# A change to a kernel

A Trainium2 kernel in raw Bass. Each change is traced through the code before it is run; then its result is given, and at the end why.

## The inputs

The reference program's inputs, by name, type and shape:

~~~text
L0_attn_a_hidden_states: float32 [1, 1024, 256]
L0_attn_a_Wq_a: float32 [256, 192]
L0_attn_a_q_norm_w: float32 [192]
L0_attn_a_Wq_b: float32 [192, 3072]
L0_attn_a_Wk_rope: float32 [256, 64]
L0_attn_a_Wkv_a: float32 [256, 64]
L0_attn_a_kv_norm_w: float32 [64]
L0_attn_a_Wkv_b: float32 [64, 4096]
L0_attn_a_Wo: float32 [2048, 256]
L0_attn_b_W_q: float32 [256, 256]
L0_attn_b_W_k: float32 [256, 256]
L0_attn_b_W_v: float32 [256, 256]
L0_attn_b_W_o: float32 [256, 256]
L0_ffn_gate_w: float32 [8, 256]
L0_ffn_w1: float32 [8, 256, 352]
L0_ffn_w2: float32 [8, 176, 256]
L0_ffn_sw1: float32 [176, 256]
L0_ffn_sw2: float32 [176, 256]
L0_ffn_sw3: float32 [256, 176]
L1_attn_a_w_qkv: float32 [256, 768]
L1_attn_a_w_out: float32 [256, 256]
L1_attn_b_Wu: float32 [256, 256]
L1_attn_b_bu: float32 [256]
L1_attn_b_Wv: float32 [256, 256]
L1_attn_b_bv: float32 [256]
L1_attn_b_Wg1: float32 [64, 256]
L1_attn_b_bg1: float32 [64]
L1_attn_b_Wg2: float32 [256, 64]
L1_attn_b_bg2: float32 [256]
L1_attn_b_conv_w: float32 [256, 1, 3]
L1_attn_b_conv_b: float32 [256]
L1_ffn_W1: float32 [1024, 256]
L1_ffn_W2: float32 [256, 1024]
L1_ffn_W3: float32 [1024, 256]
~~~

## The kernel

This version passes the check below. Parts that the changes do not touch are left out, as marked.

~~~python
from contextlib import ExitStack
import concourse.bass as bass
from concourse import mybir
ALU = mybir.AluOpType
ACT = mybir.ActivationFunctionType
AX = mybir.AxisListType.X
F32 = mybir.dt.float32
F32R = mybir.dt.float32r
BF16 = mybir.dt.bfloat16
P = 128
T, D = 1024, 256
NT = T // P
KD = D // P
LN_EPS = 1e-5
H = 16
NP = H // 2
# ... lines 17 to 29 left out
NFF = FF // P
# ... lines 31 to 39 left out
    def sem(self, name):
        return self.ctx.enter_context(self.nc.semaphore(f"{self.tag}_{name}"))
# ... lines 42 to 53 left out
def has_next(i):
    return not (isinstance(i, int) and i >= NT - 1)
# ... lines 56 to 161 left out
def latent_projections(nc, g, dram):
    with ExitStack() as ctx:
# ... lines 164 to 177 left out
        qat0 = b.sb("qat0", [P, P])
        qat1 = b.sb("qat1", [QR1, P])
# ... lines 180 to 185 left out
        ps_t = b.ps("ps_t", [P, 512])
# ... lines 187 to 218 left out
        def _(sp):
# ... lines 220 to 224 left out
            with sp.Fori(1, NP) as p:
                load(p, False)
        @block.tensor
        def _(pe):
            def step(i, one, two, three, four, least):
# ... lines 230 to 243 left out
                if three:
# ... lines 245 to 250 left out
                    pe.transpose(ps_t[:, 0:P], qa[:, 0:P], g.ident[:])
                    pe.transpose(ps_t[0:QR1, P:2 * P], qa[:, P:QL], g.ident[:])
                    pe.transpose(ps_t[:, 2 * P:3 * P], kck[:, 0:2, :], g.ident[:])
                    pe.transpose(ps_t[:, 3 * P:4 * P], kck[:, 1:3, :], g.ident[:]).then_inc(lat_t_done, 1)
# ... lines 255 to 273 left out
                if three:
# ... lines 275 to 281 left out
                    for n in range(2):
                        pe.matmul(ps_r[:, n, :], qat0[:], g.wr0[:, n * 512:(n + 1) * 512], start=True, stop=False)
                        mm = pe.matmul(ps_r[:, n, :], qat1[:], g.wr1[:, n * 512:(n + 1) * 512], start=False, stop=True)
                    mm.then_inc(rope_mm, 1)
                if four:
# ... lines 287 to 290 left out
                    for c in range(NP):
# ... lines 292 to 297 left out
        def _(act):
            def step(i, one, two, three, four, least):
# ... lines 300 to 309 left out
                if three:
# ... lines 311 to 315 left out
                    act.activation(qat0[:], ps_t[:, 0:P], ACT.Copy).then_inc(lat_evac, 1)
                    act.activation(qat1[:], ps_t[0:QR1, P:2 * P], ACT.Copy).then_inc(lat_evac, 1)
                    act.activation(g.kt_h[:, :, ds(t * P, P)], ps_t[:, 2 * P:4 * P].rearrange("p (a c) -> p a c", a=2),
                                   ACT.Copy).then_inc(lat_evac, 1)
                if two:
                    t = i - 1
                    if least == 1:
                        act.wait_ge(g.loaded_wr, 16 * 5)
                        act.activation(g.wr0, g.wr0, ACT.Copy, scale=g.qnw0[:, 0:1]).then_inc(wr_scaled, 1)
                        act.activation(g.wr1, g.wr1, ACT.Copy, scale=g.qnw1[:, 0:1]).then_inc(wr_scaled, 1)
                    act.wait_ge(w_done, t + 1)
                    act.activation(g.wq[:, ds(t, 1), 0:P].squeeze(1), ps_w[:, 0:P], ACT.Copy,
                                   scale=g.qnw0[:, 0:1]).then_inc(w_evac, 1)
                    act.activation(g.wq[0:QR1, ds(t, 1), P:2 * P].squeeze(1), ps_w[0:QR1, P:2 * P], ACT.Copy,
                                   scale=g.qnw1[:, 0:1]).then_inc(w_evac, 1)
                    act.activation(g.wvo[:, ds(t, 1), :].squeeze(1), ps_w[:, 2 * P:512], ACT.Copy,
                                   scale=g.kvw[:, 0:1]).then_inc(w_evac, 1)
                if one:
# ... lines 334 to 336 left out
                    act.activation(xt_h[:], ps_x[:, 0:KD * P], ACT.Copy).then_inc(xt_hi, 1)
                if two:
                    t = i - 1
                    act.wait_ge(kr_done, t + 1)
                    act.activation(kck[:, 2, :], kck[:, 0, :], ACT.Copy).then_inc(key_copied, 1)
                if three:
# ... lines 343 to 346 left out
                    act.activation(rot, ps_r[:].rearrange("p a (h c) -> p (a h) c", c=DR),
                                   ACT.Copy).then_inc(rot_copied, 1)
                if four:
                    t = i - 3
                    act.wait_ge(qr_t_done, t + 1)
                    act.activation(g.qrt[:, 0:4, ds(t * P, P)], ps_q[:, 0, :].rearrange("p (a c) -> p a c", a=4),
                                   ACT.Copy).then_inc(qr_evac, 1)
            act.wait_ge(g.loaded_wa, 16)
            act.activation(wa_h[:], g.wa[:], ACT.Copy).then_inc(wa_split, 1)
            staged(4, act, step)
        @block.vector
        def _(v):
            def step(i, one, two, three, four, least):
# ... lines 360 to 401 left out
                if three:
                    t = i - 2
                    v.wait_ge(lat_evac, 3 * t + 3)
                    v.tensor_tensor(g.kt_l[:, :, ds(t * P, P)], ps_t[:, 2 * P:4 * P].rearrange("p (a c) -> p a c", a=2),
# ... lines 406 to 428 left out
        def _(pool):
            pool.wait_ge(g.neg_half_set, 1)
            def step(i, one, two, three, four, least):
# ... lines 432 to 441 left out
                if three:
                    t = i - 2
                    pool.wait_ge(lat_evac, 3 * t + 2)
                    pool.tensor_copy(g.qat0[:, ds(t * P, P)], qat0[:]).then_inc(qat_kept, 1)
                    pool.tensor_copy(g.qat1[:, ds(t * P, P)], qat1[:]).then_inc(qat_kept, 1)
# ... lines 447 to 461 left out
            pool.tensor_scalar(g.kvw_s[:], g.kvw[:], float((DN + DR) ** -0.5), None, ALU.mult).then_inc(g.kvw_scaled, 1)
class CausalHeads:
    UNITS = [(head, block) for head in range(2) for block in range(NT // 4)]
    NU = len(UNITS)
# ... lines 466 to 468 left out
    SLOTS_S, SLOTS_T = 2, 3
# ... lines 470 to 472 left out
    def __init__(self, b, g, width, space=None):
# ... lines 474 to 478 left out
        assert [blk for _, blk in self.UNITS] == [0, 1, 0, 1]
        self.NS, self.NTR = self.s_off[-1], self.t_off[-1]
        assert self.NS % self.SLOTS_S == 0 and self.NTR % self.SLOTS_T == 0
        rows = self.t_off[2]
# ... lines 483 to 489 left out
        self.ps_s = b.ps("ps_s", [P, self.SLOTS_S, 512])
        self.ps_t = b.ps("ps_t", [P, self.SLOTS_T, 512])
# ... lines 492 to 498 left out
        self.exp_done = b.sem("exp_done")
        self.value_done = b.sem("value_done")
        self.u_read = b.sem("u_read")
    def score_jobs(self, n, s, u, has_next):
# ... lines 503 to 512 left out
        return [((k + 0.2) / len(found) * self.AHEAD,) + job for k, job in enumerate(found)]
    def make_ones(self, v):
        v.tensor_scalar(self.ones[:], self.g.ident[:], 0.0, 1.0, ALU.mult, ALU.add).then_inc(self.ones_done, 1)
    def scores(self, pe, n, s, u, i, product, first):
        head = self.UNITS[u][0]
        q, k0, k1 = self.S_JOBS[u][i]
        job = self.s_off[u] + i
        if not (first and job < self.SLOTS_S):
            pe.wait_ge(self.max_done, self.NS * n + job - self.SLOTS_S + 1)
        out = self.ps_s[:, job % self.SLOTS_S, 0:(k1 - k0) * P]
# ... lines 523 to 528 left out
    def transposed(self, pe, n, s, u, i, product_t, first):
        head, blk = self.UNITS[u]
        k, q0 = self.T_JOBS[u][i]
        job = self.t_off[u] + i
        if i == 0:
            pe.wait_ge(self.diag_done, self.NU * n + u + 1)
        if not (first and job < self.SLOTS_T):
            pe.wait_ge(self.exp_done, self.NTR * n + job - self.SLOTS_T + 1)
        out = self.ps_t[:, job % self.SLOTS_T, (q0 - 4 * blk) * P:4 * P]
# ... lines 538 to 543 left out
    def values(self, pe, n, s, u, j, value, first):
        head, blk = self.UNITS[u]
# ... lines 546 to 548 left out
        pe.wait_ge(self.exp_done, self.NTR * n + self.t_off[u] + q + 1)
# ... lines 550 to 554 left out
    def tensor_step(self, pe, n, s, u, product, product_t, value, has_prev, has_next, first, extra=None):
# ... lines 556 to 558 left out
        jobs += [(job[0], 0, k) for k, job in enumerate(scores)]
# ... lines 560 to 573 left out
    def exponential(self, act, n, u, i, first):
        blk = self.UNITS[u][1]
        k, q0 = self.T_JOBS[u][i]
        job = self.t_off[u] + i
        if i == 0 and not (first and u < 2):
            act.wait_ge(self.value_done, self.NU * n + u - 1)
        act.wait_ge(self.trans_done, self.NTR * n + job + 1)
        cols = slice((q0 - 4 * blk) * P, 4 * P)
        act.activation(self.p[:, self.p_row[u] + k, cols], self.ps_t[:, job % self.SLOTS_T, cols],
                       ACT.Exp).then_inc(self.exp_done, 1)
    def maxima(self, v, n, u, first, part="all"):
        early = self.EARLY if self.UNITS[u][1] else 0
        start = early if part == "rest" else 0
        head, blk = self.UNITS[u]
# ... lines 588 to 592 left out
        for i, (q, k0, k1) in enumerate(self.S_JOBS[u]):
            if i < start or (part == "early" and i >= early):
                continue
            job = self.s_off[u] + i
            j = q - 4 * blk
            out = self.part[:, j, k0 // 4:k0 // 4 + 1] if halves else self.negmax[:, u % 2, j:j + 1]
            v.wait_ge(self.scores_done, self.NS * n + job + 1)
            v.tensor_reduce(out, self.ps_s[:, job % self.SLOTS_S, 0:(k1 - k0) * P], AX, ALU.max,
# ... lines 601 to 614 left out
        head, blk = self.UNITS[u]
# ... lines 616 to 630 left out
class NarrowHeads(CausalHeads):
# ... lines 632 to 642 left out
    def values(self, pe, n, s, u, j, value, first):
        head, blk = self.UNITS[u]
        if j == 0 and not (first and u < 2):
            pe.wait_ge(self.u_read, self.NU * n + u - 1)
        for k in range(j * (blk + 1), (j + 1) * (blk + 1)):
            q0 = self.T_JOBS[u][k][1] - 4 * blk
            pe.wait_ge(self.exp_done, self.NTR * n + self.t_off[u] + k + 1)
# ... lines 650 to 653 left out
    def transpose_back(self, pe, n, blk, first):
        pe.wait_ge(self.u_read, self.NU * n + 2 + blk + 1)
        if not (first and blk == 0):
            pe.wait_ge(self.back_read, 2 * n + blk)
        for q in range(4):
            mm = pe.transpose(self.ps_o[:, q, :], self.ot[:, blk, q * P:(q + 1) * P], self.g.ident[:])
        mm.then_inc(self.back_done, 1)
    def keep(self, act, n, u, first):
        head, blk = self.UNITS[u]
        rows = slice(head * self.WIDE, head * self.WIDE + self.width)
        act.wait_ge(self.value_done, self.NU * n + u + 1)
        if not first:
            act.wait_ge(self.back_done, 2 * n - 1 + blk)
        act.activation(self.ot[rows, blk, :], self.ps_u[rows, u % 2, :], ACT.Copy).then_inc(self.u_read, 1)
    def result(self, v, n, blk, out):
        v.wait_ge(self.back_done, 2 * n + blk + 1)
        v.tensor_copy(out(n, 4 * blk), self.ps_o[:].rearrange("p q (h c) -> p q h c", h=2)[:, :, :, 0:self.width]
                      ).then_inc(self.back_read, 1)
    def vector_step(self, v, n, u, out, has_prev, has_next, first):
        for ahead, part in ((1, "rest"), (2, "early")):
            w = u + ahead
            if w < self.NU:
                if part == "rest" or self.UNITS[w][1]:
                    self.maxima(v, n, w, first, part)
            elif has_next and (part == "rest" or self.UNITS[w - self.NU][1]):
                self.maxima(v, n + 1, w - self.NU, False, part)
        if u < 2 and has_prev:
            self.result(v, n - 1, u, out)
def double_pairs(eng, body):
    for s in range(2):
        body(s, s, s == 0, False)
    with eng.Fori(1, NP // 2 - 1) as j:
        for s in range(2):
            body(2 * j + s, s, False, False)
    for s in range(2):
        body(NP - 2 + s, s, False, s == 1)
class LatentTiles:
    TILES = [(head, q) for head in range(2) for q in range(NT)]
    NTL = len(TILES)
    GROUPS = [[(k, min(k + 4, q + 1)) for k in range(0, q + 1, 4)] for _, q in TILES]
    NU = NTL // 2
# ... lines 695 to 719 stand in the diff
    def slot(self, s, job):
        return (s + job) % self.SLOTS_T
    def tile_turned(self, n, i, last):
        return self.count(n, self.group_job[last, i, len(self.GROUPS[i]) - 1])
    def row(self, u):
        return (u % 2) * 6
def latent_heads(nc, g, dram):
    lt = LatentTiles()
    NTL, NG, NU = lt.NTL, lt.NG, lt.NU
    with ExitStack() as ctx:
        b = Bufs(nc, ctx, "a2")
        wq0 = b.sb("wq0", [P, P])
        wq1 = b.sb("wq1", [QR1, P])
        q_h = b.sb("q_h", [P, 2, 2, T], F32R)
        q_l = b.sb("q_l", [P, 2, 2, T], F32R)
        p = g.space[:, 0:lt.SLOTS_P * T].rearrange("p (s c) -> p s c", s=lt.SLOTS_P)
        pt_h = b.sb("pt_h", [P, lt.ROWS, 2 * P], F32R)
        pt_l = b.sb("pt_l", [P, lt.ROWS, 2 * P], F32R)
        v3 = b.sb("v3", [P, NT, 3, KL], F32R)
        after_p = lt.SLOTS_P * T
        u_corr = g.space[:, after_p:after_p + 4 * P].rearrange("p (s c) -> p s c", s=2)
        g.den = g.space[:, after_p + 4 * P:after_p + 4 * P + T]
        waiter = g.space[0:1, after_p + 4 * P + T:after_p + 5 * P + T].rearrange("p (s c) -> p s c", s=2)
        negmax = b.sb("negmax", [P, lt.SLOTS_P])
        rows_out = nc.dram_tensor("a2_rows", (NP, 2 * T), F32).ap()
        after_w = after_p + 5 * P + T
        wsum = g.space[:, after_w:after_w + 2 * NTL].rearrange("p (s i) -> p s i", s=2)
        rows_s = g.space[0:NTL, after_w + 2 * NTL:after_w + 2 * NTL + P]
        ps_s = b.ps("ps_s", [P, 2, 2, 512])
        ps_t = b.ps("ps_t", [P, lt.SLOTS_T, 512])
        ps_u = b.ps("ps_u", [P, 2, 512])
        wq_loaded = b.sem("wq_loaded")
        q_hi = b.sem("q_hi")
        rope_hi = b.sem("rope_hi")
        rope_lo = b.sem("rope_lo")
        v_split = b.sem("v_split")
        scores_done = b.sem("scores_done")
        max_done = b.sem("max_done")
        exp_done = b.sem("exp_done")
        divided_done = b.sem("divided_done")
# ... lines 760 to 765 stand in the diff
        u_kept = b.sem("u_kept")
        block = ctx.enter_context(nc.Block())
        HALVES = (slice(0, KL), slice(KL, P))
        @block.sync
        def _(sp):
            def load(n):
                sp.dma_start(wq0[:], g.wq[:, ds(n, 1), 0:P].squeeze(1)).then_inc(wq_loaded, 16)
                sp.dma_start(wq1[:], g.wq[0:QR1, ds(n, 1), P:2 * P].squeeze(1)).then_inc(wq_loaded, 16)
            def spread(n, first, last):
                sp.wait_ge(slot_free, lt.count(n, lt.sums_job[last]))
                if not first:
                    sp.wait_ge(divided_done, n)
                sp.dma_start(rows_out[ds(n, 1)].squeeze(0).rearrange("(i p) -> i p", p=P), rows_s).then_inc(rows_stored, 16)
                sp.wait_ge(rows_stored, 16 * n + 16)
                for head, rows in enumerate(HALVES):
                    sp.dma_start(g.den[rows, :], rows_out[ds(n, 1), head * T:(head + 1) * T].broadcast_to([KL, T])
# ... lines 782 to 788 stand in the diff
            sp.wait_ge(turned, lt.AHEAD)
            load(1)
            double_pairs(sp, pair)
        @block.tensor
        def _(pe):
            def scores(n, s, i, first):
# ... lines 795 to 800 stand in the diff
                    own = k1 == q + 1
                    split3(pe, out, (q_h[:, s, head, rows], q_l[:, s, head, rows]),
                           (g.kt_h[:, head, keys], g.kt_l[:, head, keys]), True, not own)
                    if own:
                        pe.matmul(out[:, (q - k0) * P:(q - k0 + 1) * P], g.ident_b[:], g.causal[:],
                                  start=False, stop=True).then_inc(scores_done, 1)
            def turn(n, s, i, last):
                pe.wait_ge(exp_done, NTL * n + i + 1)
                for j, (k0, k1) in enumerate(lt.GROUPS[i]):
                    job = lt.group_job[last, i, j]
                    pe.wait_ge(slot_free, lt.count(n, job) - lt.SLOTS_T)
                    for k in range(k0, k1):
                        mm = pe.transpose(ps_t[:, lt.slot(s, job), (k - k0) * P:(k - k0 + 1) * P],
                                          p[:, i % lt.SLOTS_P, k * P:(k + 1) * P], g.ident[:])
                    mm.then_inc(turned, 1)
            def turn_sums(n, s, last):
                job = lt.sums_job[last]
                pe.wait_ge(slot_free, lt.count(n, job) - lt.SLOTS_T)
                pe.transpose(ps_t[0:NTL, lt.slot(s, job), 0:P], wsum[:, s, :], g.ident[:]).then_inc(turned, 1)
            def values(n, u, first, last):
                head, q = lt.TILES[2 * u]
                pe.wait_ge(turned_hi, NG * n + lt.g_off[2 * u + 2])
                pe.wait_ge(slot_free, lt.tile_turned(n, 2 * u + 1, last))
                if not (first and u < 2):
                    pe.wait_ge(u_kept, NU * n + u - 1)
                for k in range(q + 2):
                    cols = slice(0 if k <= q else P, 2 * P)
                    for part in (pt_h, pt_l):
# ... lines 829 to 847 stand in the diff
                    if i % 2 == 0:
                        if i > 0:
                            values(n, i // 2 - 1, first, last)
                        elif not first:
# ... lines 852 to 862 stand in the diff
            pe.wait_ge(v_split, 3)
            for i in range(2):
                scores(0, 0, i, True)
            double_pairs(pe, pair)
            values(NP - 1, NU - 1, False, True)
        @block.scalar
        def _(act):
            def exponential(n, s, i, first, last):
                _, q = lt.TILES[i]
                act.wait_ge(max_done, NTL * n + i + 1)
                if i >= lt.SLOTS_P:
                    act.wait_ge(turned, lt.tile_turned(n, i - lt.SLOTS_P, last))
                elif not first:
                    act.wait_ge(turned, lt.tile_turned(n - 1, i - lt.SLOTS_P + NTL, False))
                act.activation(p[:, i % lt.SLOTS_P, 0:(q + 1) * P],
                               ps_s[:, i % 2].rearrange("p a c -> p (a c)")[:, 0:(q + 1) * P], ACT.Exp,
                               bias=negmax[:, i % lt.SLOTS_P:i % lt.SLOTS_P + 1],
                               accum_out=wsum[:, s, i:i + 1]).then_inc(exp_done, 1)
            def high_part(n, s, i, first, last):
                u = i // 2
                if i % 2 == 0 and not (first and u < 2):
                    act.wait_ge(value_done, NU * n + u - 1)
                for j, (k0, k1) in enumerate(lt.GROUPS[i]):
                    job = lt.group_job[last, i, j]
                    act.wait_ge(turned, lt.count(n, job))
                    act.activation(pt_h[:, lt.row(u) + k0:lt.row(u) + k1, i % 2 * P:(i % 2 + 1) * P],
                                   ps_t[:, lt.slot(s, job), 0:(k1 - k0) * P].rearrange("p (k c) -> p k c", c=P),
                                   ACT.Copy).then_inc(turned_hi, 1)
            def result(n, u, first):
                head, _ = lt.TILES[2 * u]
                act.wait_ge(value_done, NU * n + u + 1)
# ... lines 894 to 914 stand in the diff
                    elif i == 1 and not first:
                        result(n - 1, NU - 1, False)
                    if i + 2 < NTL:
                        exponential(n, s, i + 2, first, last)
                    elif not last:
                        exponential(n + 1, 1 - s, i + 2 - NTL, False, None)
            for head in range(2):
                act.activation(q_h[HALVES[head], 0, head, :], g.qrt[HALVES[head], 0, :], ACT.Copy).then_inc(rope_hi, 1)
# ... lines 923 to 929 stand in the diff
            for i in range(2):
                exponential(0, 0, i, True, False)
            double_pairs(act, pair)
            result(NP - 1, NU - 1, False)
        @block.vector
        def _(v):
            def maximum(n, i):
                _, q = lt.TILES[i]
                v.wait_ge(scores_done, NTL * n + i + 1)
                v.tensor_reduce(negmax[:, i % lt.SLOTS_P:i % lt.SLOTS_P + 1],
                                ps_s[:, i % 2].rearrange("p a c -> p (a c)")[:, 0:(q + 1) * P], AX, ALU.max,
                                negate=True).then_inc(max_done, 1)
            def reciprocals(n, s, first, last):
                job = lt.sums_job[last]
                v.wait_ge(turned, lt.count(n, job))
                if not first:
                    v.wait_ge(rows_stored, 16 * n)
                v.reciprocal(rows_s, ps_t[0:NTL, lt.slot(s, job), 0:P]).then_inc(slot_free, 1)
            def joined(n, u):
                head, q = lt.TILES[2 * u]
                rows = HALVES[head]
                v.wait_ge(u_copied, NU * n + u + 1)
                v.tensor_tensor(g.ut[rows, ds(n, 1), q * P:(q + 2) * P].squeeze(1), ps_u[rows, u % 2, 0:2 * P],
                                u_corr[rows, u % 2, :], ALU.add).then_inc(u_kept, 1)
            def low_part(n, s, i, last):
                u = i // 2
                for j, (k0, k1) in enumerate(lt.GROUPS[i]):
                    job = lt.group_job[last, i, j]
                    at = (slice(None), slice(lt.row(u) + k0, lt.row(u) + k1), slice(i % 2 * P, (i % 2 + 1) * P))
# ... lines 959 to 972 stand in the diff
                        reciprocals(n - 1, 1 - s, isinstance(n, int) and n == 1, False)
                    if i + 2 < NTL:
                        maximum(n, i + 2)
                    elif not last:
# ... lines 977 to 983 stand in the diff
                    elif i == 1 and not first:
                        joined(n - 1, NU - 1)
            v.wait_ge(rope_hi, 2)
            for head in range(2):
                rows = HALVES[head]
# ... lines 989 to 995 stand in the diff
            for i in range(2):
                maximum(0, i)
            double_pairs(v, pair)
            reciprocals(NP - 1, 1, False, True)
            joined(NP - 1, NU - 1)
        @block.gpsimd
        def _(pool):
            settled = [0, 0]
            def settle(s):
                at = waiter[:, s, settled[s] % 64:settled[s] % 64 + 1]
                settled[s] += 1
                pool.tensor_tensor(at, g.neg_half[0:1, 0:1], g.neg_half[0:1, 0:1], ALU.add)
            def divided(n, s):
                pool.wait_ge(g.den_loaded, 32 * n + 32)
                pool.wait_ge(u_kept, NU * n + NU)
                settle(s)
                at = g.ut[:, ds(n, 1), :].squeeze(1)
                pool.tensor_tensor(at, at, g.den, ALU.mult).then_inc(divided_done, 1)
            def rope_rows(n, s, step, first):
                head = step % 2
                rows = HALVES[head]
                if step == 0 and not first:
                    pool.wait_ge(scores_done, NTL * (n - 1))
                if step >= 2:
                    pool.wait_ge(rope_hi, 2 * n + head + 1)
                settle(s)
                if step < 2:
                    pool.tensor_copy(q_h[rows, s, head, :], g.qrt[rows, ds(n, 1), :].squeeze(1)).then_inc(rope_hi, 1)
                    pool.wait_ge(rope_hi, 2 * n + head + 1)
                else:
                    pool.tensor_tensor(q_l[rows, s, head, :], g.qrt[rows, ds(n, 1), :].squeeze(1),
                                       q_h[rows, s, head, :].bitcast(F32), ALU.subtract).then_inc(rope_lo, 1)
                    pool.wait_ge(rope_lo, 2 * n + head + 1)
                settle(s)
            def pair(n, s, first, last):
                if not last:
                    for step in range(4):
                        rope_rows(n + 1, 1 - s, step, first)
                if not first:
                    divided(n - 1, 1 - s)
            pool.wait_ge(rope_lo, 2)
            double_pairs(pool, pair)
def latent_output(nc, g, dram, w2_raw):
    CH = W1_N // NT
    with ExitStack() as ctx:
# ... lines 1041 to 1055 left out
        def _(sp):
            for n, t in enumerate(ORDER):
# ... lines 1058 to 1064 left out
        def _(pool):
            pool.wait_ge(g.den_loaded, 32 * NP)
            pool.tensor_tensor(g.ut[:, NP - 1, :], g.ut[:, NP - 1, :], g.den, ALU.mult).then_inc(divided_done, 1)
            pool.wait_ge(g.loaded_w2, 32)
            parts = [(slice(0, P), slice(0, NF - 1)), (slice(0, FTAIL), slice(NF - 1, NF))]
            for n, (rows, ks) in enumerate(parts):
# ... lines 1071 to 1075 left out
        def _(pe):
            def output(t, n0, n1):
                for n in range(n0, n1):
                    mm = pe.matmul(ps_y[:, t % 4, 0:D], g.ut[:, n, t * P:(t + 1) * P], g.wvo[:, n, :],
                                   start=(n == 0), stop=(n == NP - 1))
                return mm
            for t in range(EARLY):
                output(t, 0, NP - 1)
            pe.wait_ge(divided_done, 1)
            for t in range(NT):
                if t >= 4:
                    pe.wait_ge(y_added, t - 3)
                output(t, NP - 1 if t < EARLY else 0, NP).then_inc(y_done, 1)
        @block.scalar
        def _(act):
            for t in ORDER:
                act.wait_ge(w1_loaded[t], 16)
                act.activation(g.w1_h[:, :, chunk(t)], g.w1_raw[:, :, chunk(t)], ACT.Copy).then_inc(w1_hi, 1)
        @block.vector
        def _(v):
            for t, c in enumerate(ORDER):
# ... lines 1097 to 1102 left out
def experts(nc, g, tag, ahead=None):
    NBLK = NE + 1
    with ExitStack() as ctx:
        b = Bufs(nc, ctx, tag)
        ln = LayerNorm(b, g)
        after = TileStatistics(b, g)
# ... lines 1109 to 1224 left out
        def _(act):
            def transposed_high(t, first):
# ... lines 1227 to 1229 left out
                act.activation(xt_h[:], ps_x[:, 0:KD * P], ACT.Copy).then_inc(xt_hi, 1)
            def high_group(t, n, first):
# ... lines 1232 to 1236 left out
                act.activation(hid_h[0:m, k0:k1, :], ps_h[0:m, n % 2, 0:(k1 - k0) * P].rearrange("p (k c) -> p k c", c=P),
                               ACT.Copy).then_inc(hid_hi, 1)
# ... lines 1239 to 1366 left out
def keys_and_values(nc, g, dram, xt_h, xt_l, wqk_h, wqk_l, wvo_h, wvo_l, vo):
    with ExitStack() as ctx:
# ... lines 1369 to 1384 left out
        def _(pe):
            pe.wait_ge(g.loaded_wb, 16)
            for n, (left, right) in enumerate(((0, 1), (2, 3))):
# ... lines 1388 to 1412 left out
        def _(act):
            for n, (hi, scale) in enumerate(((wqk_h, D ** -0.5), (wvo_h, 1.0))):
                act.wait_ge(w_done, n + 1)
                act.activation(hi[:], ps_w[:, n, :].rearrange("p (m c) -> p m c", m=KD), ACT.Copy,
                               scale=scale).then_inc(w_hi, 1)
            def high(t):
                act.wait_ge(ln.xn_read, t + 1)
                act.activation(xt_h[:, :, tokens(t)], ps_x[:, t % 2, 0:D].rearrange("p (m c) -> p m c", m=KD),
                               ACT.Copy).then_inc(xt_hi, 1)
            high(0)
            for t in range(NT):
                if t + 1 < NT:
                    high(t + 1)
                act.wait_ge(vo_done, t + 1)
                act.activation(vo[:, t, :], ps_v[:, t % 2, 0:D], ACT.Copy).then_inc(vo_copied, 1)
        @block.vector
        def _(v):
# ... lines 1430 to 1432 left out
            for n, (hi, lo, scale) in enumerate(((wqk_h, wqk_l, D ** -0.5), (wvo_h, wvo_l, 1.0))):
# ... lines 1434 to 1445 left out
def plain_queries(nc, g, xt_h, xt_l, wqk_h, wqk_l, vo):
    with ExitStack() as ctx:
# ... lines 1448 to 1456 left out
        ps_s = b.ps("ps_s", [P, 2, 512])
        ps_t = b.ps("ps_t", [P, 2, 512])
# ... lines 1459 to 1464 left out
        exp_done = b.sem("exp_done")
# ... lines 1466 to 1473 left out
        def _(pe):
            def step(i, one, two, least):
# ... lines 1476 to 1485 left out
                if two:
                    t = i - 1
                    pe.wait_ge(exp_done, t + 1)
# ... lines 1489 to 1491 left out
                    for k in range(NT):
                        mm = pe.transpose(ps_t[:, k // 4, (k % 4) * P:(k % 4 + 1) * P], p[:, k * P:(k + 1) * P],
                                          g.ident[:])
                    mm.then_inc(p_t_done, 1)
                if one:
                    pe.wait_ge(q_hi, i + 1)
                    pe.wait_ge(q_lo, i + 1)
                    for n in range(2):
                        cols = slice(n * 512, (n + 1) * 512)
                        for c in range(KD):
                            mm = split3(pe, ps_s[:, n, :], (qt_h[:, c, :], qt_l[:, c, :]),
                                        (xt_h[:, c, cols], xt_l[:, c, cols]), c == 0, c == KD - 1)
# ... lines 1504 to 1515 left out
        def _(act):
            def step(i, one, two, least):
                if one:
# ... lines 1519 to 1521 left out
                    act.activation(qt_h[:], ps_q[:, 0:KD * P].rearrange("p (m c) -> p m c", m=KD),
                                   ACT.Copy).then_inc(q_hi, 1)
                if two:
# ... lines 1525 to 1528 left out
                    act.activation(pt[:, 0:4, :], ps_t[:, 0, :].rearrange("p (k c) -> p k c", c=P),
                                   ACT.Copy).then_inc(pt_by_scalar, 1)
                if one:
# ... lines 1532 to 1534 left out
                    act.activation(p[:], ps_s[:].rearrange("p a c -> p (a c)"), ACT.Exp, bias=negmax[:, 0:1],
                                   accum_out=wsum[:]).then_inc(exp_done, 1)
            staged(2, act, step)
        @block.vector
        def _(v):
            def step(i, one, two, least):
# ... lines 1541 to 1544 left out
                if two:
# ... lines 1546 to 1549 left out
                    v.tensor_copy(pt[:, 4:8, :], ps_t[:, 1, :].rearrange("p (k c) -> p k c", c=P))\
                        .then_inc(pt_by_vector, 1)
                if one:
                    v.wait_ge(scores_done, i + 1)
                    v.tensor_reduce(negmax[:], ps_s[:].rearrange("p a c -> p (a c)"), AX, ALU.max,
# ... lines 1555 to 1560 left out
                if one:
                    v.wait_ge(exp_done, i + 1)
# ... lines 1563 to 1579 left out
def heads_projections(nc, g, dram):
    with ExitStack() as ctx:
# ... lines 1582 to 1592 left out
        ps_t = b.ps("ps_t", [P, 4, 512])
# ... lines 1594 to 1617 left out
        def _(pe):
            def step(i, one, two, three, least):
                if three:
# ... lines 1621 to 1626 left out
                    for c in range(2 * NP):
                        mm = pe.transpose(ps_t[:, c // 4, (c % 4) * P:(c % 4 + 1) * P], flat[:, c * P:(c + 1) * P],
                                          g.ident[:])
                    mm.then_inc(st_t_done, 1)
                if two:
# ... lines 1632 to 1639 left out
                    for out, cols, sem in ((ps_qk[:], slice(0, 2 * D), qk_done), (ps_v[:, 0:D], slice(2 * D, 3 * D), v_done)):
                        for c in range(KD):
                            cs = slice(c * P, (c + 1) * P)
                            mm = split3(pe, out, (xt_h[:, t % 2, cs], xt_l[:, t % 2, cs]), (w_h[:, c, cols], w_l[:, c, cols]),
# ... lines 1644 to 1651 left out
        def _(act):
            act.wait_ge(g.loaded_wqkv, 16)
            for cols, scale in parts:
                act.activation(w_h[:, :, cols], w[:, :, cols], ACT.Copy, scale=scale).then_inc(w_hi, 1)
            def step(i, one, two, three, least):
                if three:
                    t = i - 2
                    act.wait_ge(st_t_done, t + 1)
                    for n in range(2):
                        act.activation(g.qks[:, 4 * n:4 * n + 4, ds(t * P, P)],
                                       ps_t[:, n, :].rearrange("p (k c) -> p k c", c=P), ACT.Copy).then_inc(by_scalar, 1)
                if two:
# ... lines 1664 to 1667 left out
                    for a in range(2):
                        act.activation(HIGH[a], twice[a], ACT.Copy).then_inc(st_hi, 1)
                    act.wait_ge(v_done, t + 1)
                    act.activation(g.vh[:, :, ds(t, 1), :, 0:HD].squeeze(2), ps_v[:, 0:D].rearrange("p (n h c) -> p n h c", h=2, c=HD),
                                   ACT.Copy).then_inc(v_kept, 1)
                if one:
# ... lines 1674 to 1676 left out
                    act.activation(xt_h[:, i % 2], ps_x[:, i % 2, 0:KD * P], ACT.Copy).then_inc(xt_hi, 1)
            unrolled(3, step)
        @block.vector
        def _(v):
            def step(i, one, two, three, least):
# ... lines 1682 to 1685 left out
                if least == 0:
                    for n, (cols, scale) in enumerate(parts):
                        v.wait_ge(w_hi, n + 1)
                        v.scalar_tensor_tensor(w_l[:, :, cols], w[:, :, cols], scale, w_h[:, :, cols].bitcast(F32),
                                               ALU.mult, ALU.subtract).then_inc(w_lo, 1)
                if three:
                    t = i - 2
                    v.wait_ge(st_t_done, t + 1)
                    for n in range(2, 4):
                        v.tensor_copy(g.qks[:, 4 * n:4 * n + 4, ds(t * P, P)],
                                      ps_t[:, n, :].rearrange("p (k c) -> p k c", c=P)).then_inc(by_vector, 1)
# ... lines 1697 to 1715 left out
def head_pairs(nc, g):
    with ExitStack() as ctx:
# ... lines 1718 to 1722 left out
        slot_loaded = [b.sem(f"slot{s}_loaded") for s in range(2)]
# ... lines 1724 to 1728 left out
        def _(sp):
            def load(j, s, first):
# ... lines 1731 to 1733 left out
                for head, rows in enumerate(halves):
                    sp.dma_start(q_s[rows, s, head].bitcast(F32),
                                 g.qks[rows, ds(pair, 1), :].squeeze(1).bitcast(F32)).then_inc(slot_loaded[s], 16)
                sp.dma_start(k_s[:, s].bitcast(F32), g.qks[:, ds(pair + NP, 1), :].squeeze(1).bitcast(F32)).then_inc(slot_loaded[s], 16)
# ... lines 1738 to 1740 left out
            with sp.Fori(1, NP // 2) as j:
# ... lines 1742 to 1747 left out
        def _(pe):
# ... lines 1749 to 1755 left out
            def pair(n, s, first, last):
                one = isinstance(n, int) and n == 1
# ... lines 1758 to 1770 left out
            for j in range(4):
                att.values(pe, NP - 1, 1, att.NU - 1, j, value, False)
            for blk in range(2):
                att.transpose_back(pe, NP - 1, blk, False)
        @block.scalar
        def _(act):
            def pair(n, s, first, last):
                one = isinstance(n, int) and n == 1
# ... lines 1779 to 1787 left out
            for u in (2, 3):
                att.keep(act, NP - 1, u, False)
        @block.vector
        def _(v):
# ... lines 1792 to 1796 left out
            for head, rows in enumerate(halves[::-1]):
# ... lines 1798 to 1803 left out
            for blk in range(2):
                att.result(v, NP - 1, blk, out)
def heads_output(nc, g, dram):
    CH = FF // NT
    with ExitStack() as ctx:
        b = Bufs(nc, ctx, "c3")
        after = TileStatistics(b, g)
# ... lines 1811 to 1821 left out
        ps_t = b.ps("ps_t", [P, 512])
# ... lines 1823 to 1835 left out
        def _(pe):
# ... lines 1837 to 1842 left out
            def step(i, one, least):
# ... lines 1844 to 1846 left out
                for c in range(KD):
                    mm = pe.transpose(ps_t[:, c * P:(c + 1) * P], on[:, c * P:(c + 1) * P], g.ident[:])
# ... lines 1849 to 1857 left out
        def _(act):
            for k in range(0, NFF, 2):
                act.wait_ge(had_done, k // 2 + 1)
                act.activation(fly[:, 0, k:k + 2, :], ps_f[:, k:k + 2, :], ACT.Copy, scale=FF ** -0.5).then_inc(fly_start, 1)
            act.wait_ge(g.ffn_loaded, 48)
            def step(i, one, least):
# ... lines 1864 to 1866 left out
                act.activation(ot[:], ps_t[:, 0:D].rearrange("p (k c) -> p k c", c=P), ACT.Copy).then_inc(ot_copied, 1)
                cols = ds(i * CH, CH)
                act.activation(g.w13_h[:, :, :, cols], g.w13_raw[:, :, :, cols], ACT.Copy).then_inc(w13_hi, 1)
            staged(1, act, step)
        @block.vector
        def _(v):
            def step(i, one, two, least):
# ... lines 1874 to 1880 left out
                if two:
                    t = i - 1
                    cols = ds(t * CH, CH)
                    v.wait_ge(w13_hi, t + 1)
                    v.tensor_tensor(g.w13_l[:, :, :, cols], g.w13_raw[:, :, :, cols], g.w13_h[:, :, :, cols].bitcast(F32),
# ... lines 1886 to 1896 left out
        def _(pool):
            pool.wait_ge(fly_start, NFF // 2)
            done = 0
            for stage in range(3):
# ... lines 1901 to 1903 left out
                if stage:
                    pool.wait_ge(fly_done, done)
                for a in range(src.shape[1]):
                    pool.tensor_tensor(dst[:, a, 0], src[:, a, 0], src[:, a, 1], ALU.add).then_inc(fly_done, 1)
                    pool.tensor_tensor(dst[:, a, 1], src[:, a, 0], src[:, a, 1], ALU.subtract).then_inc(fly_done, 1)
                    done += 2
            after.gpsimd_power(pool)
def many_head_attention(nc, g, dram):
    with ExitStack() as ctx:
# ... lines 1913 to 1917 left out
        with ExitStack() as hctx:
            h = Bufs(nc, hctx, "ch")
            g.qks = h.sb("qks", [P, 2 * NP, T], F32R)
            g.vh = h.sb("vh", [P, NP, NT, 2, HD + 1])
# ... lines 1922 to 1925 left out
HT = NT // 2
def feed_forward(nc, g, tag, first):
    with ExitStack() as ctx:
        b = Bufs(nc, ctx, tag)
        ln = CarriedNorm(b, g)
        after = TileStatistics(b, g)
# ... lines 1932 to 1955 left out
        def _(pe):
# ... lines 1957 to 1960 left out
            def features(s):
                half, f = divmod(s, NFF)
                fs = slice(f * P, (f + 1) * P)
                for n, (ps, sem) in enumerate(((ps_g, gate_done), (ps_u, up_done))):
                    if s >= 2:
                        pe.wait_ge(full_done, s - 1)
                    for c in range(KD):
                        mm = split3(pe, ps[:, s % 2, :], (g.w13_h[:, n, c, fs], g.w13_l[:, n, c, fs]),
                                    (xt_h[:, half, c, :], xt_l[:, half, c, :]), c == 0, c == KD - 1)
                    mm.then_inc(sem, 1)
            def output(t):
                cols = slice(t % HT * P, (t % HT + 1) * P)
                if t >= 2:
                    pe.wait_ge(y_added, t - 1)
                for f in range(NFF):
                    if t % HT == 0:
                        pe.wait_ge(hid_lo, t // HT * NFF + f + 1)
                    mm = split3(pe, ps_y[:, t % 2, 0:D], (hid_h[:, f, cols], hid_l[:, f, cols]),
# ... lines 1979 to 1999 left out
        def _(act):
            def high(t):
                act.wait_ge(ln.xn_read, t + 1)
                act.activation(xt_h[:, t // HT, :, t % HT * P:(t % HT + 1) * P],
                               ps_x[:, t % 2, 0:D].rearrange("p (c q) -> p c q", c=KD), ACT.Copy).then_inc(xt_hi, 1)
# ... lines 2005 to 2009 left out
            def hidden_high(s):
# ... lines 2011 to 2013 left out
                act.activation(hid_h[:, s % NFF, :], full[:, s % 2, :], ACT.Copy).then_inc(hid_hi, 1)
            for t in range(HT):
                high(t)
            if first:
                act.activation(g.w2f_h[:], g.w2f[:], ACT.Copy).then_inc(w2_hi, 1)
            for s in range(2 * NFF):
                gate(s)
                if s < NFF and s % 2:
                    high(HT + s // 2)
# ... lines 2023 to 2027 left out
        def _(v):
            def low(t):
                v.wait_ge(xt_hi, t + 1)
                half, cols = t // HT, slice(t % HT * P, (t % HT + 1) * P)
                v.tensor_tensor(xt_l[:, half, :, cols], ps_x[:, t % 2, 0:D].rearrange("p (c q) -> p c q", c=KD),
                                xt_h[:, half, :, cols].bitcast(F32), ALU.subtract).then_inc(xt_lo, 1)
# ... lines 2034 to 2046 left out
            for t in range(HT):
                low(t)
                ln.vector_scale(v, t + 2)
            ln.vector_last(v)
            for f in range(NFF):
                hidden(f)
                if f % 2:
                    t = HT + f // 2
                    low(t)
# ... lines 2056 to 2087 left out
def gated_cumsum(nc, g, dram):
    M = KD
    GH = D // 4
    with ExitStack() as ctx:
        b = Bufs(nc, ctx, "d")
        ln = CarriedNorm(b, g)
        after = TileStatistics(b, g)
# ... lines 2095 to 2147 left out
        def _(pe):
# ... lines 2149 to 2155 left out
            def product(out, cols, n):
                for c in range(KD):
                    mm = split3(pe, out, (w_h[:, c, cols], w_l[:, c, cols]), (xt_h[:, c, halves[n]], xt_l[:, c, halves[n]]),
# ... lines 2159 to 2197 left out
        def _(act):
            for t in range(NT):
                act.wait_ge(ln.xn_read, t + 1)
                act.activation(xt[:, :, t * P + 1:(t + 1) * P + 1],
                               ps_x[:, t % 2, 0:D].rearrange("p (c q) -> p c q", c=KD), ACT.Copy).then_inc(xt_full, 1)
                if t == HT:
                    act.wait_ge(loaded, 16)
                    act.activation(w_h[:], w[:], ACT.Copy).then_inc(w_hi, 1)
# ... lines 2206 to 2215 left out
        def _(v):
# ... lines 2217 to 2235 left out
            def convolve(c):
# ... lines 2237 to 2239 left out
                for n, tap in enumerate((0, 2)):
# ... lines 2241 to 2277 left out
def clear_released_semaphores(nc):
    done = sorted(nc.released_uncleared_semaphores)
    runs = []
    for n in done:
# ... lines 2282 to 2290 left out
def build(nc, dram, out):
    with ExitStack() as ctx:
# ... lines 2293 to 2303 left out
        g.kvw_s = b.sb("kvw_s", [P, 1])
# ... lines 2305 to 2326 left out
        with ExitStack() as actx:
            a = Bufs(nc, actx, "a")
            g.wvo = a.sb("wvo", [P, NP, D])
            g.den_loaded = a.sem("den_loaded")
            g.u_space = a.sb("u", [P, NT * H * (KL + 1)])
            g.ut = g.u_space[:, 0:NP * T].rearrange("p (n t) -> p n t", n=NP)
            with ExitStack() as hctx:
# ... lines 2334 to 2337 left out
                g.qrt = h.sb("qrt", [P, NP, T])
                g.qat0 = h.sb("qat0", [P, T])
                g.qat1 = h.sb("qat1", [QR1, T])
                g.wq = h.sb("wq", [P, NP, 2 * P])
# ... lines 2342 to 2400 left out
def kernel(**inputs):
# ... lines 2402 to 2406 left out
    rows = lambda a: np.ascontiguousarray(a.reshape(KD, P, -1).transpose(1, 0, 2))
# ... lines 2408 to 2417 left out
    arrays["wh"] = np.ascontiguousarray(heads.reshape(NP, 2, P, WH_N).transpose(0, 2, 1, 3))
# ... lines 2419 to 2457 left out
~~~

## The check

Each version is built for the chip and then run in the instruction-level simulator with its race detector on. The run must end, and the outputs must be finite and agree with the reference within bounds. A version can fail by a data race, a semaphore race, a deadlock, NaN or inf, wrong values, a read of memory that it has not written, or a refusal by the build. The simulator fills memory that was never written with NaN and refuses most reads of bytes that still belong to an earlier tile.

## Change 1, to the kernel above

~~~diff
--- before.py
+++ after.py
@@ -695,25 +695,26 @@
     SLOTS_P = 4
     SLOTS_T = 2
     ROWS = 6 + 8
-    QUERIES_AT = (3, 8)
+    QUERIES_AT = (6, 7)
+    FREE_BANK = 1
     def __init__(self):
         self.g_off = [0]
         for groups in self.GROUPS:
             self.g_off.append(self.g_off[-1] + len(groups))
         self.NG = self.g_off[-1]
-        self.group_job, self.query_job, self.sums_job = {}, {}, {}
+        self.group_job, self.sums_job = {}, {}
         for last in (False, True):
             count = 0
             for i, groups in enumerate(self.GROUPS):
                 for j in range(len(groups)):
                     self.group_job[last, i, j] = count
                     count += 1
-                if i in self.QUERIES_AT and not last:
-                    self.query_job[self.QUERIES_AT.index(i)] = count
-                    count += 1
             self.sums_job[last] = count
         self.JOBS = self.sums_job[False] + 1
         self.AHEAD = 2
+        for half, i in enumerate(self.QUERIES_AT):
+            assert i % 2 == half and len(self.GROUPS[i]) == 2
+            assert all(len(self.GROUPS[k]) == 1 for k in (i + 2, i + 4))
         assert self.JOBS % 2 == 1 and self.SLOTS_T == 2 and self.NTL % self.SLOTS_P == 0
     def count(self, n, job):
         return self.AHEAD + self.JOBS * n + job + 1
@@ -760,6 +761,8 @@
         turned = b.sem("turned")
         turned_hi = b.sem("turned_hi")
         slot_free = b.sem("slot_free")
+        query_done = b.sem("query_done")
+        query_read = b.sem("query_read")
         rows_stored = b.sem("rows_stored")
         value_done = b.sem("value_done")
         u_copied = b.sem("u_copied")
@@ -782,7 +785,7 @@
                                  ).then_inc(g.den_loaded, 16)
             def pair(n, s, first, last):
                 if not (isinstance(n, int) and n + 2 >= NP):
-                    sp.wait_ge(turned, lt.count(n, lt.query_job[1]))
+                    sp.wait_ge(query_done, 2 * n + 2)
                     load(n + 2)
                 spread(n, first, last)
             load(0)
@@ -795,6 +798,8 @@
                 head, q = lt.TILES[i]
                 if not (first and i < 2):
                     pe.wait_ge(exp_done, NTL * n + i - 1)
+                if i - 6 in lt.QUERIES_AT and not (isinstance(n, int) and n == NP - 1):
+                    pe.wait_ge(query_read, 2 * n + lt.QUERIES_AT.index(i - 6) + 1)
                 rows = slice(q * P, (q + 1) * P)
                 for bank, (k0, k1) in enumerate(lt.GROUPS[i]):
                     out, keys = ps_s[:, i % 2, bank, 0:(k1 - k0) * P], slice(k0 * P, k1 * P)
@@ -829,19 +834,19 @@
                         mm = pe.matmul(ps_u[:, u % 2, cols], v3[:, k, head:head + 2, :], part[:, lt.row(u) + k, cols],
                                        start=(k == 0 and part is pt_h), stop=(k == q + 1 and part is pt_l))
                 mm.then_inc(value_done, 1)
-            def queries(n, half, slot):
+            def queries(n, half, out, done):
                 if half == 0:
                     pe.wait_ge(wq_loaded, 32 * n + 32)
                 cols = slice(half * 512, (half + 1) * 512)
-                pe.matmul(ps_t[:, slot, :], wq0[:], g.qat0[:, cols], start=True, stop=False)
-                pe.matmul(ps_t[:, slot, :], wq1[:], g.qat1[:, cols], start=False, stop=True).then_inc(turned, 1)
+                pe.matmul(out, wq0[:], g.qat0[:, cols], start=True, stop=False)
+                pe.matmul(out, wq1[:], g.qat1[:, cols], start=False, stop=True).then_inc(done, 1)
             def pair(n, s, first, last):
                 for i in range(NTL):
                     if i + 2 < NTL:
                         scores(n, s, i + 2, first)
                     elif not last:
                         if i + 2 == NTL:
-                            pe.wait_ge(slot_free, lt.count(n, lt.query_job[1]))
+                            pe.wait_ge(query_read, 2 * n + 2)
                             pe.wait_ge(rope_lo, 2 * n + 4)
                         scores(n + 1, 1 - s, i + 2 - NTL, False)
                     turn(n, s, i, last)
@@ -852,11 +857,11 @@
                             values(n - 1, NU - 1, False, False)
                     if i in lt.QUERIES_AT and not last:
                         half = lt.QUERIES_AT.index(i)
-                        pe.wait_ge(slot_free, lt.count(n, lt.query_job[half]) - lt.SLOTS_T)
-                        queries(n + 1, half, lt.slot(s, lt.query_job[half]))
+                        pe.wait_ge(exp_done, NTL * n + i + 1)
+                        queries(n + 1, half, ps_s[:, half, lt.FREE_BANK, :], query_done)
                 turn_sums(n, s, last)
             for half in range(2):
-                queries(0, half, half)
+                queries(0, half, ps_t[:, half, :], turned)
             pe.wait_ge(g.loaded_const, 16 * g.N_CONST)
             pe.wait_ge(slot_free, lt.AHEAD)
             pe.wait_ge(rope_lo, 2)
@@ -894,21 +899,20 @@
                 if not (first and u < 2):
                     act.wait_ge(u_kept, NU * n + u - 1)
                 act.activation(u_corr[HALVES[head], u % 2, :], ps_u[HALVES[1 - head], u % 2, 0:2 * P], ACT.Copy).then_inc(u_copied, 1)
-            def high(n, s, half, slot, first):
+            def high(n, s, half, bank, first):
                 if half == 0 and not first:
                     act.wait_ge(scores_done, NTL * (n - 1))
                 cols = slice(half * 512, (half + 1) * 512)
                 for head in range(2):
                     rows = HALVES[1 - head]
-                    act.activation(q_h[rows, s, head, cols], ps_t[rows, slot, :], ACT.Copy,
+                    act.activation(q_h[rows, s, head, cols], bank[rows, :], ACT.Copy,
                                    scale=g.kvw_s[rows, 0:1]).then_inc(q_hi, 1)
             def pair(n, s, first, last):
                 for i in range(NTL):
                     if i - 1 in lt.QUERIES_AT and not last:
                         half = lt.QUERIES_AT.index(i - 1)
-                        job = lt.query_job[half]
-                        act.wait_ge(turned, lt.count(n, job))
-                        high(n + 1, 1 - s, half, lt.slot(s, job), first)
+                        act.wait_ge(query_done, 2 * n + half + 1)
+                        high(n + 1, 1 - s, half, ps_s[:, half, lt.FREE_BANK, :], first)
                     high_part(n, s, i, first, last)
                     if i % 2 and i > 1:
                         result(n, i // 2 - 1, first)
@@ -923,7 +927,7 @@
             act.wait_ge(g.kvw_scaled, 1)
             for half in range(2):
                 act.wait_ge(turned, half + 1)
-                high(0, 0, half, half, True)
+                high(0, 0, half, ps_t[:, half, :], True)
             act.wait_ge(g.vext_done, NT)
             for part in (0, 2):
                 act.activation(v3[:, :, part, :], g.vext[:, :, 0:KL], ACT.Copy).then_inc(v_split, 1)
@@ -959,14 +963,14 @@
                     v.wait_ge(turned_hi, NG * n + lt.g_off[i] + j + 1)
                     v.tensor_tensor(pt_l[at], ps_t[:, lt.slot(s, job), 0:(k1 - k0) * P].rearrange("p (k c) -> p k c", c=P),
                                     pt_h[at].bitcast(F32), ALU.subtract).then_inc(slot_free, 1)
-            def low(n, s, half, slot):
+            def low(n, s, half, bank, done):
                 cols = slice(half * 512, (half + 1) * 512)
                 v.wait_ge(q_hi, 4 * n + 2 * half + 2)
                 for head in range(2):
                     rows = HALVES[1 - head]
-                    op = v.scalar_tensor_tensor(q_l[rows, s, head, cols], ps_t[rows, slot, :], g.kvw_s[rows, 0:1],
+                    op = v.scalar_tensor_tensor(q_l[rows, s, head, cols], bank[rows, :], g.kvw_s[rows, 0:1],
                                                 q_h[rows, s, head, cols].bitcast(F32), ALU.mult, ALU.subtract)
-                op.then_inc(slot_free, 1)
+                op.then_inc(done, 1)
             def pair(n, s, first, last):
                 for i in range(NTL):
                     if i == 0 and not first:
@@ -977,7 +981,7 @@
                         maximum(n + 1, i + 2 - NTL)
                     if i - 1 in lt.QUERIES_AT and not last:
                         half = lt.QUERIES_AT.index(i - 1)
-                        low(n + 1, 1 - s, half, lt.slot(s, lt.query_job[half]))
+                        low(n + 1, 1 - s, half, ps_s[:, half, lt.FREE_BANK, :], query_read)
                     low_part(n, s, i, last)
                     if i % 2 and i > 1:
                         joined(n, i // 2 - 1)
@@ -989,7 +993,7 @@
                 v.tensor_tensor(q_l[rows, 0, head, :], g.qrt[rows, 0, :], q_h[rows, 0, head, :].bitcast(F32),
                                 ALU.subtract).then_inc(rope_lo, 1)
             for half in range(2):
-                low(0, 0, half, half)
+                low(0, 0, half, ps_t[:, half, :], slot_free)
             v.wait_ge(v_split, 2)
             v.tensor_tensor(v3[:, :, 1, :], g.vext[:, :, 0:KL], v3[:, :, 0, :].bitcast(F32),
                             ALU.subtract).then_inc(v_split, 1)
~~~

### Trace

1. The diff, in order.
   - `LatentTiles`: `QUERIES_AT` goes from (3, 8) to (6, 7), `FREE_BANK = 1` is new, query jobs leave the job count, asserts are added.
   - Semaphores `query_done` and `query_read` are new.
   - Sync `pair`: `load(n + 2)` waits on `query_done`.
   - Tensor `scores`: a `query_read` wait for tiles 12 and 13. `queries` takes an output and a semaphore. `pair` writes queries to `ps_s[:, half, 1, :]` after an `exp_done` wait. The wait before the next pair's scores becomes `query_read`.
   - Scalar `high` and vector `low` take a `bank`. `low` also takes the semaphore to increment.
   - The prologue keeps `ps_t`, `turned` and `slot_free`.

2. Constants. `GROUPS` for q = 0..7 has lengths 1,1,1,1,2,2,2,2, so 12 per head and 24 per pair. `sums_job` is 24 for both values of `last`, and `JOBS` is 25, odd. Tiles 6 and 7 are (0,6) and (0,7) with two groups. Tiles 8, 10 and 9, 11 have q = 0, 2 and 1, 3 with one group each. `i % 2 == half` gives 6%2 = 0 and 7%2 = 1. All asserts hold.

3. Do the `ps_t` slots still match the counts? `count(n, job)` is 3 + 25n + job; `slot` is (s + job) % 2 with s = n % 2. The global index 2 + 25n + job has the same parity as s + job. Per pair `turned` receives 24 group increments and one from `turn_sums`; `slot_free` receives 24 from `low_part` and one from `reciprocals`. The prologue gives each 2, which is `AHEAD`. Pair 1, job 0: it waits `slot_free` for 28 - 2 = 26, the count of pair 0's job 23, whose slot (0 + 23) % 2 = 1 equals pair 1's (1 + 0) % 2 = 1. Consistent.

4. Is the new bank free when the query writes it? Half 0 of pair n writes `ps_s[:, 0, 1, :]` after `pe.wait_ge(exp_done, NTL * n + i + 1)`, which is 16n+7: tile 6's exponential is complete. That exponential waited `max_done` for 16n+7, so tile 6's maximum is complete too. Half 1 writes `ps_s[:, 1, 1, :]` after 16n+8, tile 7. Tile 8 was already written by `scores(n, s, 8)` earlier in the same iteration, but with its one group at `bank` 0.

5. Do later tiles touch bank 1 early? Tile 8 reads columns 0:128, tile 10 reads 0:384, tile 9 reads 0:256 and tile 11 reads 0:512, all in bank 0. The Trainium skill's PSUM page gives a bank as 2 KiB, 512 fp32 values, and has a first matmul clear the flags of its own bank only. Neither the query's `start=True` nor that of tiles 8 to 11 reaches the other bank. Engines working on the two banks do not collide.

6. Next writer of bank 1: tile 12 (q = 4, two groups) in slot 0, and tile 13 in slot 1. `i - 6 in lt.QUERIES_AT` is true for exactly 12 and 13, and waits `query_read` for 2n+1 and 2n+2. `low(n + 1, ...)` in pair n increments once per half, so after pair n's half 0 the count is 2n+1. In the last pair nothing is queried; n is the int `NP - 1` = 7 there, and the wait is skipped. In the hardware loop n is 2*j + s, at most 5. Pair 6 waits 13 and 14, and its queries run because `last` is false.

7. Are both readers behind `query_read`? Scalar reads the bank in two activations, each incrementing `q_hi`. Vector waits `q_hi` for 4(n+1) + 2*half + 2, the total after this half's second one: the prologue gives 4, each pair 4 more. Vector then reads, so Scalar and Vector do not meet on the bank. `op.then_inc(done, 1)` sits on the second head's instruction only. Is the first head's covered? The PSUM page calls VectorE's queue strict FIFO, though the VectorE page says a drain gap is no visibility fence for same-engine reads. Here the later access is a PE write after the second instruction's completion, and the two instructions form one in-order stream of equal shape, so the first's reads are behind it. Closed by that order.

8. Does the query reach readers in time? Scalar at i = 7 waits `query_done` for 2n+1, at i = 8 for 2n+2; PE increments on the second accumulating matmul of each half. Both operands are those of the prologue call; the output is [128, 512] fp32, one bank. `bank[rows, :]` slices an access pattern as `u_corr[HALVES[head], ...]` does. `scalar_tensor_tensor` has one PSUM tensor input, which the PSUM page allows.

9. Is there a cycle around tiles 6 to 8? PE i = 6: `scores` 8 needs exp 6, issued by Scalar at i = 4; `turn(6)` needs jobs 6 and 7 freed by Vector at i = 5; `values(2)` needs `high_part(5)`, `low_part(5)` and joined u = 0; then the query. Scalar i = 6 needs `turn(6)` and maximum 8, both ahead of or independent of the query. Scalar i = 7 waits for the query, then `high_part(7)`. PE i = 7 issues `scores` 9 and `turn(7)`, needing exp 7 (Scalar i = 5) and `low_part(6)`. Vector i = 7 needs `scores` 9, then `q_hi`. Scalar i = 8 waits for half 1, issued after `turn(7)`; `turn(7)`'s second job needs only job 9. Then PE i = 10 waits on Vector i = 7, and PE i = 11 on Vector i = 8, which needs `scores` 10 from PE i = 8. No edge points back.

10. Weights: `queries(n + 1)` waits `wq_loaded` 32n+64. Sync issues `load(n + 1)` in its pair n-1 after `query_done` 2n, i.e. after both halves for pair n have read `wq0` and `wq1`. Load 1 follows `turned` 2 from the prologue. Before reaching pair n-1, Sync runs `spread(n - 2)`, whose `slot_free` is met by `reciprocals` at the start of pair n-1. No circular wait with tile 6 of pair n.

11. Buffers `q_h` and `q_l` of stage 1-s: `high(n + 1)` waits `scores_done` 16n when not first, so pair n-1's scores have finished reading them; Vector follows through `q_hi`. Before `scores(n + 1, 1 - s, 0)` PE waits `query_read` 2n+2, which covers both halves of both tensors, and `rope_lo` 2n+4 for the rope rows. The removed `slot_free` wait for the query job is replaced here.

12. Semaphore sources: `query_done` is raised only by PE, `query_read` only by Vector, each in order. Leftover names: no printed line uses `query_job`. The total number of semaphores held rests on left-out lines; two are added and the Trainium skill gives 256 per NeuronCore.

13. Weighing: no fault was found. The riskiest new access is the query write into bank 1 of a score slot that tiles 8 to 11 keep using; it is closed in front by `pe.wait_ge(exp_done, NTL * n + i + 1)` and behind by the `query_read` wait in `scores`. The forecast is a pass, with the unseen semaphore total as the small remainder.

Verdict before the run: it passes the check (chance of passing: 92 in 100).

### Result

The version passed the check. It also gave the right result on a Trainium2 chip.

## Why change 1 passed

A near version deadlocked:

~~~text
DeadlockException: Deadlock detected!
simulate(): machine quiescent with 32 timeline(s) still parked — deadlock:
  core 0 I-1175: parked on SemWait { wait: SyncWait { sync_type: semaphore, id: 157, ant_name: Some("a2_slot_free"), wait_mode: sem_ge_imm, wait_value: Some(202), wait_reg: None }, receive_overhead_ns: 0 }
  core 0 I-3336: parked on SemWait { wait: SyncWait { sync_type: semaphore, id: 159, ant_name: Some("a2_query_read"), wait_mode: sem_ge_imm, wait_value: Some(15), wait_reg: None }, receive_overhead_ns: 29 }
[cut]
~~~

From that version to this one:

~~~diff
--- before.py
+++ after.py
@@ -799,5 +799,5 @@
                 if not (first and i < 2):
                     pe.wait_ge(exp_done, NTL * n + i - 1)
-                if i - 6 in lt.QUERIES_AT:
+                if i - 6 in lt.QUERIES_AT and not (isinstance(n, int) and n == NP - 1):
                     pe.wait_ge(query_read, 2 * n + lt.QUERIES_AT.index(i - 6) + 1)
                 rows = slice(q * P, (q + 1) * P)
~~~

The easiest break is the score bank lent to the queries. `queries(n + 1, half, ps_s[:, half, lt.FREE_BANK, :], query_done)` writes bank 1 of slot 0 after tile 6's exponential, and of slot 1 after tile 7's. Tiles 8 to 11 have one group each, so they use bank 0 only. Tiles 12 and 13 are the first to write bank 1 again. The wait on `query_read` in `scores` holds them until `low` has read the query, and `low` itself runs behind Scalar's reads through `q_hi`.

That wait must ask only for increments that happen. `low(n + 1, ...)` raises `query_read` twice in each of pairs 0 to 6 and not in the last, so the total is 14. Tile 12 of pair 7 would ask for 2 * 7 + 0 + 1 = 15. The near version did: I-3336 is parked on `a2_query_read` at 15, a value that only this wait in `scores` asks for. The other wait that the cut message prints, `a2_slot_free` at 202, equals `count(7, 24)` = 2 + 175 + 24 + 1, likely Sync's `spread` of the last pair, stuck behind it. The added `not (isinstance(n, int) and n == NP - 1)` drops the wait where no query was written. The deciding rule comes from the code, and the message confirms it: a wait may not exceed the increments ever issued.

The trace in hindsight. The forecast was right. Step 6 decided it: it counts two `query_read` increments a pair, sees that the last pair issues none and that the wait is skipped there, which is exactly what the near version lacked. Steps 4, 5 and 7 close the bank's reuse before, during and after the loan. Step 12 left the semaphore total to unprinted lines; the passing build settles that doubt. Step 7 takes the first head's read as covered by queue order and equal shapes, an inference; the simulator's race detector accepted it, and the one chip run gave the right result.

To carry over. When a buffer is lent to another user and its owner waits for the return, check that the wait is skipped in the iteration where nothing is lent, by comparing its largest value with the total of increments.
